# A change to a kernel

A Trainium2 kernel in Tile. Each change is traced through the code before it is run; then its result is given, and at the end why.

## The kernel

This version passes the check below.

~~~python
from contextlib import ExitStack
import concourse.bass as bass
import concourse.tile as tile
from concourse import mybir
from concourse.masks import make_identity
from concourse._compat import with_exitstack
F32 = mybir.dt.float32
U8 = mybir.dt.uint8
AF = mybir.ActivationFunctionType
ALU = mybir.AluOpType
AX = mybir.AxisListType
PSUM = bass.MemoryType.PSUM
P = 128
NEG = -1.0e30
@with_exitstack
def kernel_body(
    ctx: ExitStack,
    tc: tile.TileContext,
    x: bass.AP,
    adj: bass.AP,
    map_w: bass.AP,
    map_wT: bass.AP,
    map_b: bass.AP,
    q_wT: bass.AP,
    q_b: bass.AP,
    k_wT: bass.AP,
    k_b: bass.AP,
    gcn_w: bass.AP,
    gcn_b: bass.AP,
    gcn_WT: bass.AP,
    wq: bass.AP,
    wk: bass.AP,
    wv: bass.AP,
    wo: bass.AP,
    bo: bass.AP,
    out: bass.AP,
):
    nc = tc.nc
    B, S, D = x.shape
    KC = D // P
    DK = 64
    H0 = D // DK
    PR = H0 // 2
    INNER = wq.shape[1]
    H1 = INNER // DK
    IC = INNER // P
    G = 2
    T = G * S
    NB = B // G
    SCALE = 1.0 / 8.0
    const = ctx.enter_context(tc.tile_pool(name="const", bufs=1))
    ps = ctx.enter_context(tc.tile_pool(name="ps", bufs=2, space=PSUM))
    ps2 = ctx.enter_context(tc.tile_pool(name="ps2", bufs=3, space=PSUM))
    def mm_bank(name):
        return ps.tile([P, 512], F32, tag="bank", name=name)
    ident = const.tile([P, P], F32, name="ident")
    make_identity(nc, ident)
    mhalf = const.tile([P, G * H0], F32, name="mhalf")
    nc.gpsimd.memset(mhalf, -0.5)
    w_map = const.tile([P, KC, D], F32, name="w_map")
    w_q = const.tile([P, KC, D], F32, name="w_q")
    w_k = const.tile([P, KC, D], F32, name="w_k")
    w_g = const.tile([P, KC, D], F32, name="w_g")
    w_q1 = const.tile([P, KC, INNER], F32, name="w_q1")
    w_k1 = const.tile([P, KC, INNER], F32, name="w_k1")
    w_v1 = const.tile([P, KC, INNER], F32, name="w_v1")
    w_o1 = const.tile([P, IC, D], F32, name="w_o1")
    b_m = const.tile([P, D], F32, name="b_m")
    b_g = const.tile([P, D], F32, name="b_g")
    b_o = const.tile([P, D], F32, name="b_o")
    b_q = const.tile([P, KC], F32, name="b_q")
    b_k = const.tile([P, KC], F32, name="b_k")
    nc.sync.dma_start(out=w_map, in_=map_wT.rearrange("(c p) o -> p c o", p=P))
    nc.sync.dma_start(out=b_m, in_=map_b[None, :].broadcast_to([P, D]))
    nc.scalar.dma_start(out=b_o, in_=bo[None, :].broadcast_to([P, D]))
    nc.scalar.dma_start(out=w_q1, in_=wq.rearrange("(c p) o -> p c o", p=P))
    nc.scalar.dma_start(out=w_k1, in_=wk.rearrange("(c p) o -> p c o", p=P))
    nc.scalar.dma_start(out=w_v1, in_=wv.rearrange("(c p) o -> p c o", p=P))
    nc.scalar.dma_start(out=w_o1, in_=wo.rearrange("(c p) o -> p c o", p=P))
    nc.vector.tensor_scalar_mul(w_q1, w_q1, SCALE)
    with tc.tile_pool(name="prep", bufs=1) as prep:
        mw = prep.tile([P, KC, D], F32, name="mw")
        nc.sync.dma_start(out=mw, in_=map_w.rearrange("(c p) i -> p c i", p=P))
        bm_col = prep.tile([P, KC], F32, name="bm_col")
        nc.sync.dma_start(out=bm_col, in_=map_b.rearrange("(c p) -> p c", p=P))
        for nm, srcT, bias, w_dst, b_dst, sc in (
            ("q", q_wT, q_b, w_q, b_q, SCALE),
            ("k", k_wT, k_b, w_k, b_k, 1.0),
        ):
            wT = prep.tile([P, KC, D], F32, name=f"wT_{nm}")
            nc.sync.dma_start(out=wT, in_=srcT.rearrange("(c p) o -> p c o", p=P))
            b_col = prep.tile([P, KC], F32, name=f"b_col_{nm}")
            nc.sync.dma_start(out=b_col, in_=bias.rearrange("(c p) -> p c", p=P))
            for ic in range(KC):
                pw = mm_bank(f"pw_{nm}_{ic}")
                for dc in range(KC):
                    nc.tensor.matmul(
                        pw,
                        lhsT=mw[:, dc, ic * P : (ic + 1) * P],
                        rhs=wT[:, dc, :],
                        start=(dc == 0),
                        stop=(dc == KC - 1),
                    )
                nc.scalar.mul(w_dst[:, ic, :], pw, sc)
            pb = mm_bank(f"pb_{nm}")
            for oc in range(KC):
                for dc in range(KC):
                    nc.tensor.matmul(
                        pb[:, oc : oc + 1],
                        lhsT=wT[:, dc, oc * P : (oc + 1) * P],
                        rhs=bm_col[:, dc : dc + 1],
                        start=(dc == 0),
                        stop=(dc == KC - 1),
                    )
            nc.vector.tensor_add(b_dst, pb[:, :KC], b_col)
            if sc != 1.0:
                nc.vector.tensor_scalar_mul(b_dst, b_dst, sc)
        gw = prep.tile([P, KC, D], F32, name="gw")
        nc.sync.dma_start(out=gw, in_=gcn_w.rearrange("(c p) i -> p c i", p=P))
        gb_col = prep.tile([P, KC], F32, name="gb_col")
        nc.sync.dma_start(out=gb_col, in_=gcn_b.rearrange("(c p) -> p c", p=P))
        bd = prep.tile([P, P], F32, name="bd")
        nc.vector.memset(bd, 0.0)
        for j in range(2):
            nc.sync.dma_start(out=bd[j * DK : (j + 1) * DK, j * DK : (j + 1) * DK], in_=gcn_WT)
        gb_wide = prep.tile([P, KC, P], F32, name="gb_wide")
        nc.vector.tensor_copy(gb_wide, gb_col[:, :, None].broadcast_to([P, KC, P]))
        for ic in range(KC + 1):
            pg = mm_bank(f"pg_{ic}")
            for c in range(KC):
                nc.tensor.matmul(
                    pg[:, c * P : (c + 1) * P],
                    lhsT=gw[:, c, ic * P : (ic + 1) * P] if ic < KC else gb_wide[:, c, :],
                    rhs=bd,
                    start=True,
                    stop=True,
                )
            nc.scalar.copy(w_g[:, ic, :] if ic < KC else b_g, pg)
    keep4 = ctx.enter_context(tc.tile_pool(name="keep4", bufs=4))
    keep3 = ctx.enter_context(tc.tile_pool(name="keep3", bufs=3))
    keep2 = ctx.enter_context(tc.tile_pool(name="keep2", bufs=2))
    work3 = ctx.enter_context(tc.tile_pool(name="work3", bufs=3))
    work2 = ctx.enter_context(tc.tile_pool(name="work2", bufs=2))
    small = ctx.enter_context(tc.tile_pool(name="small", bufs=6))
    W = DK + 2
    sems = []
    for i in range(2):
        t = const.tile([P, G, H0, W], F32, name=f"sem{i}")
        nc.vector.memset(t[:, :, :, DK:], 1.0)
        sems.append(t)
    def rsqrt(dst, src, n, floor, eps):
        op, by = (ALU.max, floor) if eps is None else (ALU.add, eps)
        nc.vector.tensor_scalar(dst, src, by, None, op)
        nc.gpsimd.tensor_tensor(dst, dst, mhalf[:, :n], ALU.pow)
    def normed(xg, nm):
        st = small.tile([P, nc.vector.BN_STATS_DIM], F32, tag="st", name=f"st_{nm}")
        nc.vector.bn_stats(st, xg)
        mv = small.tile([P, nc.vector.BN_AGGR_DIM], F32, tag="mv", name=f"mv_{nm}")
        nc.vector.bn_aggr(mv, st)
        rstd = small.tile([P, 1], F32, tag="rstd", name=f"rstd_{nm}")
        rsqrt(rstd, mv[:, 1:2], 1, None, 1e-5)
        hn = work3.tile([P, D], F32, tag="hn", name=f"hn_{nm}")
        nc.vector.tensor_scalar(hn, xg, mv[:, 0:1], rstd, ALU.subtract, ALU.mult)
        return hn
    def transposed(src, dst, relu, nm):
        pt = ps2.tile([P, G, KC, S], F32, tag="two", name=f"pt_{nm}")
        for g in range(G):
            for c in range(KC):
                nc.tensor.transpose(pt[:, g, c, :], src[g][:, c * P : (c + 1) * P], ident)
        if relu:
            nc.scalar.activation(dst, pt, AF.Relu)
        else:
            nc.scalar.copy(dst, pt)
    class Block:
        def __init__(self, b):
            self.b = b
            self.f = {}
        def cols(self, g):
            return slice(g * S, (g + 1) * S)
        def load(self):
            b = self.b
            self.xt = keep4.tile([P, G, D], F32, tag="xt", name=f"xt_{b}")
            nc.sync.dma_start(out=self.xt, in_=x[b * G : (b + 1) * G].rearrange("g s d -> s g d"))
            self.at = keep2.tile([P, G, S], U8, tag="at", name=f"at_{b}")
            nc.sync.dma_start(out=self.at, in_=adj[b * G : (b + 1) * G].rearrange("g s t -> s g t"))
        def masks(self):
            b = self.b
            self.neg1 = keep4.tile([P, G, S], F32, tag="neg1", name=f"neg1_{b}")
            nc.vector.tensor_scalar(self.neg1, self.at, 0.0, NEG, ALU.is_equal, ALU.mult)
            self.neg0 = keep2.tile([P, G, S], F32, tag="neg0", name=f"neg0_{b}")
            nc.vector.tensor_scalar(self.neg0, self.at, 0.0, NEG, ALU.not_equal, ALU.mult)
            self.free0 = keep2.tile([P, G], F32, tag="free0", name=f"free0_{b}")
            nc.vector.tensor_scalar(self.free0, self.at[:, :, 0], 0.0, None, ALU.is_equal)
        def norm0(self, g):
            self.f["hn0", g] = normed(self.xt[:, g, :], f"0_{self.b}_{g}")
        def h0(self):
            self.hT = keep2.tile([P, G, KC, S], F32, tag="hT", name=f"hT_{self.b}")
            transposed([self.f["hn0", g] for g in range(G)], self.hT, True, f"h0_{self.b}")
        def m(self, g):
            b = self.b
            pm = mm_bank(f"pm_{b}_{g}")
            for c in range(KC):
                nc.tensor.matmul(
                    pm,
                    lhsT=self.hT[:, g, c, :],
                    rhs=w_map[:, c, :],
                    start=(c == 0),
                    stop=(c == KC - 1),
                )
            m = work2.tile([P, D], F32, tag="m", name=f"m_{b}_{g}")
            nc.vector.tensor_add(m, pm, b_m)
            n = work3.tile([P, D], F32, tag="n", name=f"n_{b}_{g}")
            nc.scalar.activation(n, m, AF.Square)
            rn = small.tile([P, H0], F32, tag="rn", name=f"rn_{b}_{g}")
            nc.vector.tensor_reduce(rn, n.rearrange("p (h d) -> p h d", d=DK), AX.X, ALU.add)
            rsqrt(rn, rn, H0, 1e-16, None)
            nc.gpsimd.tensor_tensor(
                n.rearrange("p (h d) -> p h d", d=DK),
                m.rearrange("p (h d) -> p h d", d=DK),
                rn[:, :, None].broadcast_to([P, H0, DK]),
                ALU.mult,
            )
            self.f["n", g] = n
        def nT_of(self):
            self.nT = keep2.tile([P, G, PR, S], F32, tag="nT", name=f"nT_{self.b}")
            transposed([self.f["n", g] for g in range(G)], self.nT, False, f"n_{self.b}")
        def qk(self, nm, w, bias, half):
            if half == 0:
                self.f[nm] = keep2.tile([P, KC, T], F32, tag=nm, name=f"{nm}_{self.b}")
            pq = mm_bank(f"p{nm}_{self.b}_{half}").rearrange("p (c t) -> p c t", t=T)
            for j in range(2):
                oc = 2 * half + j
                for c in range(KC):
                    nc.tensor.matmul(
                        pq[:, j, :],
                        lhsT=w[:, c, oc * P : (oc + 1) * P],
                        rhs=self.hT[:, :, c, :],
                        start=(c == 0),
                        stop=(c == KC - 1),
                    )
            nc.vector.tensor_add(
                self.f[nm][:, 2 * half : 2 * half + 2, :],
                pq,
                bias[:, 2 * half : 2 * half + 2, None].broadcast_to([P, 2, T]),
            )
        def q0(self, half):
            self.qk("qT", w_q, b_q, half)
        def k0(self, half):
            self.qk("kT", w_k, b_k, half)
        def sem(self, g):
            pv = mm_bank(f"pv_{self.b}_{g}")
            for c in range(KC):
                nc.tensor.matmul(
                    pv,
                    lhsT=self.hT[:, g, c, :],
                    rhs=w_g[:, c, :],
                    start=(c == 0),
                    stop=(c == KC - 1),
                )
            nc.vector.tensor_add(
                sems[self.b % 2][:, g, :, :DK],
                pv.rearrange("p (h d) -> p h d", d=DK),
                b_g.rearrange("p (h d) -> p h d", d=DK),
            )
        def pairs(self, dst, lT, rT):
            for p in range(dst.shape[2]):
                for par in range(2):
                    rows = slice(par * DK, (par + 1) * DK)
                    nc.tensor.matmul(
                        dst[:, par, p, :], lhsT=lT(rows, p), rhs=rT(rows, p), start=True, stop=True
                    )
        def scores0(self, g):
            b, f, cols = self.b, self.f, self.cols(g)
            psc = ps2.tile([P, 2, PR, S], F32, tag="two", name=f"psc_{b}_{g}")
            self.pairs(psc, lambda r, p: f["qT"][r, p, cols], lambda r, p: f["kT"][r, p, cols])
            s = work3.tile([P, H0, S], F32, tag="s", name=f"s_{b}_{g}")
            nc.vector.tensor_add(
                s,
                psc.rearrange("p a c t -> p (a c) t"),
                self.neg0[:, g, None, :].broadcast_to([P, H0, S]),
            )
            mx = small.tile([P, H0], F32, tag="mx", name=f"mx_{b}_{g}")
            nc.vector.tensor_reduce(mx, s, AX.X, ALU.max, negate=True)
            z = small.tile([P, H0], F32, tag="z", name=f"z_{b}_{g}")
            f["s", g], f["mx", g], f["z", g] = s, mx, z
        def exps0(self, g, part):
            s, mx, z = (self.f[k, g] for k in ("s", "mx", "z"))
            for i in range(part * PR, (part + 1) * PR):
                h = 2 * (i % PR) + i // PR
                nc.scalar.activation(
                    s[:, i, :], s[:, i, :], AF.Exp, bias=mx[:, i : i + 1], accum_out=z[:, h : h + 1]
                )
        def near(self, g):
            b, f = self.b, self.f
            nT = self.nT
            pc = ps2.tile([P, 2, PR, S], F32, tag="two", name=f"pc_{b}_{g}")
            self.pairs(pc, lambda r, p: nT[r, g, p, :], lambda r, p: nT[r, g, p, :])
            s = f["s", g]
            nc.vector.scalar_tensor_tensor(
                s, pc.rearrange("p a c t -> p (a c) t"), 0.1, s, ALU.is_gt, ALU.mult
            )
        def near_T(self, g):
            pt = ps2.tile([P, H0, S], F32, tag="two", name=f"pt_{self.b}_{g}")
            for i in range(H0):
                nc.tensor.transpose(pt[:, i, :], self.f["s", g][:, i, :], ident)
            nearT = work2.tile([P, H0, S], F32, tag="nearT", name=f"nearT_{self.b}_{g}")
            nc.scalar.copy(nearT, pt)
            self.f["nearT", g] = nearT
        def mix0(self, g):
            b, f = self.b, self.f
            po = ps2.tile([P, H0, S], F32, tag="two", name=f"po_{b}_{g}")
            for h in range(H0):
                for half in range(2):
                    rows = slice(half * DK, (half + 1) * DK)
                    nc.tensor.matmul(
                        po[rows, h, :W],
                        lhsT=f["nearT", g][:, (h % 2) * PR + h // 2, rows],
                        rhs=sems[b % 2][:, g, h, :],
                        start=True,
                        stop=True,
                    )
            r = small.tile([P, H0], F32, tag="r", name=f"r_{b}_{g}")
            nc.vector.tensor_add(r, po[:, :, DK], f["z", g])
            nc.vector.reciprocal(r, r)
            if g == 0:
                self.x1 = keep2.tile([P, G, D], F32, tag="x1", name=f"x1_{b}")
            x1 = self.x1[:, g, :]
            nc.vector.scalar_tensor_tensor(
                x1.rearrange("p (h d) -> p h d", d=DK),
                po[:, :, :DK],
                self.free0[:, g : g + 1],
                r[:, :, None].broadcast_to([P, H0, DK]),
                ALU.mult,
                ALU.mult,
            )
            nc.vector.scalar_tensor_tensor(x1, x1, 0.0, self.xt[:, g, :], ALU.max, ALU.add)
            f["hn1", g] = normed(x1, f"1_{b}_{g}")
            nc.gpsimd.tensor_add(x1, x1, b_o)
        def h1(self):
            self.h1T = keep2.tile([P, G, KC, S], F32, tag="h1T", name=f"h1T_{self.b}")
            transposed([self.f["hn1", g] for g in range(G)], self.h1T, True, f"h1_{self.b}")
        def qk1(self, nm, w):
            pq = mm_bank(f"p{nm}_{self.b}").rearrange("p (c t) -> p c t", t=T)
            for oc in range(IC):
                for c in range(KC):
                    nc.tensor.matmul(
                        pq[:, oc, :],
                        lhsT=w[:, c, oc * P : (oc + 1) * P],
                        rhs=self.h1T[:, :, c, :],
                        start=(c == 0),
                        stop=(c == KC - 1),
                    )
            self.f[nm] = keep2.tile([P, IC, T], F32, tag=nm, name=f"{nm}_{self.b}")
            nc.scalar.copy(self.f[nm], pq)
        def q1(self):
            self.qk1("q1", w_q1)
        def k1(self):
            self.qk1("k1", w_k1)
        def v1(self):
            pv = mm_bank(f"pv1_{self.b}").rearrange("p (g o) -> p g o", g=G)
            for g in range(G):
                for c in range(KC):
                    nc.tensor.matmul(
                        pv[:, g, :],
                        lhsT=self.h1T[:, g, c, :],
                        rhs=w_v1[:, c, :],
                        start=(c == 0),
                        stop=(c == KC - 1),
                    )
            self.f["v1"] = keep2.tile([P, G, INNER], F32, tag="v1", name=f"v1_{self.b}")
            nc.scalar.copy(self.f["v1"], pv)
        def scores1(self):
            b, f = self.b, self.f
            pp = ps2.tile([P, 2, G, IC, S], F32, tag="two", name=f"ps1_{b}")
            for g in range(G):
                cols = self.cols(g)
                self.pairs(
                    pp[:, :, g, :, :],
                    lambda r, p: f["q1"][r, p, cols],
                    lambda r, p: f["k1"][r, p, cols],
                )
            s = work2.tile([P, 2, G, IC, S], F32, tag="s1", name=f"s1_{b}")
            for g in range(G):
                nc.vector.tensor_add(
                    s[:, :, g, :, :],
                    pp[:, :, g, :, :],
                    self.neg1[:, g, None, None, :].broadcast_to([P, 2, IC, S]),
                )
            mx = small.tile([P, 2, G, IC], F32, tag="mx1", name=f"mx1_{b}")
            nc.vector.tensor_reduce(mx, s, AX.X, ALU.max, negate=True)
            f["s1"], f["mx1"] = s, mx
            f["z1"] = small.tile([P, 2, G, IC], F32, tag="z1", name=f"z1_{b}")
        def exps1(self, g):
            s, mx, z = (self.f[k] for k in ("s1", "mx1", "z1"))
            for par in range(2):
                for c in range(IC):
                    nc.scalar.activation(
                        s[:, par, g, c, :],
                        s[:, par, g, c, :],
                        AF.Exp,
                        bias=mx[:, par, g, c : c + 1],
                        accum_out=z[:, par, g, c : c + 1],
                    )
        def weights1(self):
            s, z = self.f["s1"], self.f["z1"]
            nc.vector.reciprocal(z, z)
            for par in range(2):
                nc.gpsimd.tensor_tensor(
                    s[:, par],
                    s[:, par],
                    z[:, par, :, :, None].broadcast_to([P, G, IC, S]),
                    ALU.mult,
                )
        def attn_T(self):
            pt = ps2.tile([P, 2, G, IC, S], F32, tag="two", name=f"pt1_{self.b}")
            for par in range(2):
                for g in range(G):
                    for c in range(IC):
                        nc.tensor.transpose(
                            pt[:, par, g, c, :], self.f["s1"][:, par, g, c, :], ident
                        )
            aT = work2.tile([P, 2, G, IC, S], F32, tag="aT", name=f"aT_{self.b}")
            nc.scalar.copy(aT, pt)
            self.f["aT"] = aT
        def mix1(self):
            po = mm_bank(f"po1_{self.b}").rearrange("p (g c t) -> p g c t", g=G, t=S)
            for g in range(G):
                for h in range(H1):
                    par, c = h % 2, h // 2
                    nc.tensor.matmul(
                        po[par * DK : (par + 1) * DK, g, c, :],
                        lhsT=self.f["v1"][:, g, h * DK : (h + 1) * DK],
                        rhs=self.f["aT"][:, par, g, c, :],
                        start=True,
                        stop=True,
                    )
            oT = work2.tile([P, G, IC, S], F32, tag="oT", name=f"oT_{self.b}")
            nc.scalar.copy(oT, po)
            self.f["oT"] = oT
        def project(self, g):
            b = self.b
            py = mm_bank(f"py_{b}_{g}")
            for c in range(IC):
                nc.tensor.matmul(
                    py,
                    lhsT=self.f["oT"][:, g, c, :],
                    rhs=w_o1[:, c, :],
                    start=(c == 0),
                    stop=(c == IC - 1),
                )
            y = work2.tile([P, D], F32, tag="y", name=f"y_{b}_{g}")
            nc.vector.tensor_add(y, py, self.x1[:, g, :])
            nc.sync.dma_start(out=out[b * G + g], in_=y)
    TURN = (
        (-2, "load"),
        (0, "m", 0),
        (1, "scores0", 0),
        (1, "scores0", 1),
        (0, "m", 1),
        (1, "exps0", 0, 0),
        (2, "q1"),
        (1, "exps0", 0, 1),
        (2, "k1"),
        (1, "exps0", 1, 0),
        (2, "v1"),
        (1, "exps0", 1, 1),
        (1, "near", 0),
        (1, "near", 1),
        (2, "scores1"),
        (0, "q0", 0),
        (0, "nT_of"),
        (2, "exps1", 0),
        (0, "q0", 1),
        (1, "near_T", 0),
        (1, "near_T", 1),
        (2, "exps1", 1),
        (2, "weights1"),
        (0, "k0", 0),
        (-1, "masks"),
        (-1, "norm0", 0),
        (0, "k0", 1),
        (2, "attn_T"),
        (-1, "norm0", 1),
        (0, "sem", 0),
        (1, "mix0", 0),
        (1, "mix0", 1),
        (2, "mix1"),
        (0, "sem", 1),
        (-1, "h0"),
        (2, "project", 0),
        (2, "project", 1),
        (1, "h1"),
    )
    blocks = {}
    def block(b):
        if b not in blocks:
            blocks[b] = Block(b)
        return blocks[b]
    for b in range(2):
        block(b).load()
    block(0).masks()
    for g in range(G):
        block(0).norm0(g)
    block(0).h0()
    for turn in range(NB + 2):
        for back, step, *args in TURN:
            b = turn - back
            if 0 <= b < NB:
                getattr(block(b), step)(*args)
        blocks.pop(turn - 2, None)
def kernel(**inputs):
    import numpy as np
    import concourse.bacc as bacc
    from concourse.bass_utils import run_bass_kernel_spmd
    def l0(name):
        return np.asarray(inputs["L0_gnn_" + name])
    def l1(name):
        return np.asarray(inputs["L1_gnn_" + name])
    given = {
        "x": np.asarray(inputs["x"]),
        "adj": np.asarray(inputs["adj"]),
        "map_w": l0("map_w"),
        "map_wT": l0("map_w").T,
        "map_b": l0("map_b"),
        "q_wT": l0("q_w").T,
        "q_b": l0("q_b"),
        "k_wT": l0("k_w").T,
        "k_b": l0("k_b"),
        "gcn_w": l0("gcn_map_w"),
        "gcn_b": l0("gcn_map_b"),
        "gcn_WT": l0("gcn_W").T,
        "wq": l1("Wq"),
        "wk": l1("Wk"),
        "wv": l1("Wv"),
        "wo": l1("Wo"),
        "bo": l1("bo"),
    }
    nc = bacc.Bacc("TRN2", target_bir_lowering=False, num_devices=1)
    arrays, args = {}, []
    for name, a in given.items():
        a = np.ascontiguousarray(a)
        arrays[f"in_{name}"] = a
        args.append(
            nc.dram_tensor(f"in_{name}", a.shape, mybir.dt.from_np(a.dtype), kind="ExternalInput").ap()
        )
    args.append(nc.dram_tensor("out_0", given["x"].shape, F32, kind="ExternalOutput").ap())
    with tile.TileContext(nc) as tc:
        kernel_body(tc, *args)
    r = run_bass_kernel_spmd(nc, [arrays], core_ids=[0])
    return r.results[0]["out_0"]
~~~

## The check

Each version is built for the chip and then run in the instruction-level simulator with its race detector on. The run must end, and the outputs must be finite and agree with the reference within bounds. A version can fail by a data race, a semaphore race, a deadlock, NaN or inf, wrong values, a read of memory that it has not written, or a refusal by the build. The simulator fills memory that was never written with NaN and refuses most reads of bytes that still belong to an earlier tile. Tile gives a tile its slot at its first write; tiles of one tag take their slots in the order in which the code first writes them, while other ready work may be reordered; a deadlock over slots is found when the kernel is built. The race detector takes semaphore waits and drains, with what follows from them, as order. Queue order serves between TensorE's matmuls and transposes, except in the row-tile case below; on another engine it does not order a compute instruction's write after an earlier compute instruction's read, whatever the distance. It also counts as data races, when nothing orders them, two engines on one PSUM bank and 32-partition quadrant, reads included; two matmuls from different row tiles of one tiling mode into one bank and quadrant; and two Pool instructions in which different Q7 cores both read or both write the same 16 partitions, the cores being counted from each operand's start partition. A wait on an engine's compute instruction covers its earlier compute instructions. Most reads of SBUF or PSUM bytes last written under another tensor's name are refused, padding included.

## Change 1, to the kernel above

~~~diff
--- before.py
+++ after.py
@@ -148,29 +148,25 @@
         t = const.tile([P, G, H0, W], F32, name=f"sem{i}")
         nc.vector.memset(t[:, :, :, DK:], 1.0)
         sems.append(t)
-    def rsqrt(dst, src, n, floor, eps):
-        op, by = (ALU.max, floor) if eps is None else (ALU.add, eps)
-        nc.vector.tensor_scalar(dst, src, by, None, op)
-        nc.gpsimd.tensor_tensor(dst, dst, mhalf[:, :n], ALU.pow)
-    def normed(xg, nm):
+    def stats(xg, nm):
         st = small.tile([P, nc.vector.BN_STATS_DIM], F32, tag="st", name=f"st_{nm}")
         nc.vector.bn_stats(st, xg)
         mv = small.tile([P, nc.vector.BN_AGGR_DIM], F32, tag="mv", name=f"mv_{nm}")
         nc.vector.bn_aggr(mv, st)
         rstd = small.tile([P, 1], F32, tag="rstd", name=f"rstd_{nm}")
-        rsqrt(rstd, mv[:, 1:2], 1, None, 1e-5)
+        nc.vector.tensor_scalar(rstd, mv[:, 1:2], 1e-5, None, ALU.add)
+        nc.gpsimd.tensor_tensor(rstd, rstd, mhalf[:, :1], ALU.pow)
+        return mv, rstd
+    def normed(xg, mv, rstd, nm):
         hn = work3.tile([P, D], F32, tag="hn", name=f"hn_{nm}")
         nc.vector.tensor_scalar(hn, xg, mv[:, 0:1], rstd, ALU.subtract, ALU.mult)
         return hn
-    def transposed(src, dst, relu, nm):
+    def transposed(src, nm):
         pt = ps2.tile([P, G, KC, S], F32, tag="two", name=f"pt_{nm}")
         for g in range(G):
             for c in range(KC):
                 nc.tensor.transpose(pt[:, g, c, :], src[g][:, c * P : (c + 1) * P], ident)
-        if relu:
-            nc.scalar.activation(dst, pt, AF.Relu)
-        else:
-            nc.scalar.copy(dst, pt)
+        return pt
     class Block:
         def __init__(self, b):
             self.b = b
@@ -185,17 +181,21 @@
             nc.sync.dma_start(out=self.at, in_=adj[b * G : (b + 1) * G].rearrange("g s t -> s g t"))
         def masks(self):
             b = self.b
+            self.neg0 = keep2.tile([P, G, S], F32, tag="neg0", name=f"neg0_{b}")
+            nc.gpsimd.tensor_scalar(self.neg0, self.at, 0.0, NEG, ALU.is_gt, ALU.mult)
             self.neg1 = keep4.tile([P, G, S], F32, tag="neg1", name=f"neg1_{b}")
-            nc.vector.tensor_scalar(self.neg1, self.at, 0.0, NEG, ALU.is_equal, ALU.mult)
-            self.neg0 = keep2.tile([P, G, S], F32, tag="neg0", name=f"neg0_{b}")
-            nc.vector.tensor_scalar(self.neg0, self.at, 0.0, NEG, ALU.not_equal, ALU.mult)
+            nc.gpsimd.tensor_scalar(self.neg1, self.at, 0.0, NEG, ALU.is_equal, ALU.mult)
             self.free0 = keep2.tile([P, G], F32, tag="free0", name=f"free0_{b}")
-            nc.vector.tensor_scalar(self.free0, self.at[:, :, 0], 0.0, None, ALU.is_equal)
+            nc.gpsimd.tensor_scalar(self.free0, self.at[:, :, 0], 0.0, None, ALU.is_equal)
+        def stats0(self, g):
+            self.f["st0", g] = stats(self.xt[:, g, :], f"0_{self.b}_{g}")
         def norm0(self, g):
-            self.f["hn0", g] = normed(self.xt[:, g, :], f"0_{self.b}_{g}")
+            self.f["hn0", g] = normed(self.xt[:, g, :], *self.f["st0", g], f"0_{self.b}_{g}")
         def h0(self):
+            self.f["ph0"] = transposed([self.f["hn0", g] for g in range(G)], f"h0_{self.b}")
+        def h0_out(self):
             self.hT = keep2.tile([P, G, KC, S], F32, tag="hT", name=f"hT_{self.b}")
-            transposed([self.f["hn0", g] for g in range(G)], self.hT, True, f"h0_{self.b}")
+            nc.scalar.activation(self.hT, self.f["ph0"], AF.Relu)
         def m(self, g):
             b = self.b
             pm = mm_bank(f"pm_{b}_{g}")
@@ -207,26 +207,33 @@
                     start=(c == 0),
                     stop=(c == KC - 1),
                 )
-            m = work2.tile([P, D], F32, tag="m", name=f"m_{b}_{g}")
-            nc.vector.tensor_add(m, pm, b_m)
-            n = work3.tile([P, D], F32, tag="n", name=f"n_{b}_{g}")
-            nc.scalar.activation(n, m, AF.Square)
-            rn = small.tile([P, H0], F32, tag="rn", name=f"rn_{b}_{g}")
-            nc.vector.tensor_reduce(rn, n.rearrange("p (h d) -> p h d", d=DK), AX.X, ALU.add)
-            rsqrt(rn, rn, H0, 1e-16, None)
+            self.f["pm", g] = pm
+        def m_out(self, g):
+            m = work2.tile([P, D], F32, tag="m", name=f"m_{self.b}_{g}")
+            nc.vector.tensor_add(m, self.f["pm", g], b_m)
+            self.f["m", g] = m
+        def squares(self, g):
+            n = work3.tile([P, D], F32, tag="n", name=f"n_{self.b}_{g}")
+            nc.scalar.activation(n, self.f["m", g], AF.Square)
+            self.f["n", g] = n
+        def norms(self, g):
+            n = self.f["n", g].rearrange("p (h d) -> p h d", d=DK)
+            rn = small.tile([P, H0], F32, tag="rn", name=f"rn_{self.b}_{g}")
+            nc.vector.tensor_reduce(rn, n, AX.X, ALU.add)
+            nc.vector.tensor_scalar(rn, rn, 1e-16, None, ALU.max)
+            nc.gpsimd.tensor_tensor(rn, rn, mhalf[:, :H0], ALU.pow)
             nc.gpsimd.tensor_tensor(
-                n.rearrange("p (h d) -> p h d", d=DK),
-                m.rearrange("p (h d) -> p h d", d=DK),
+                n,
+                self.f["m", g].rearrange("p (h d) -> p h d", d=DK),
                 rn[:, :, None].broadcast_to([P, H0, DK]),
                 ALU.mult,
             )
-            self.f["n", g] = n
         def nT_of(self):
+            self.f["pn"] = transposed([self.f["n", g] for g in range(G)], f"n_{self.b}")
+        def nT_out(self):
             self.nT = keep2.tile([P, G, PR, S], F32, tag="nT", name=f"nT_{self.b}")
-            transposed([self.f["n", g] for g in range(G)], self.nT, False, f"n_{self.b}")
-        def qk(self, nm, w, bias, half):
-            if half == 0:
-                self.f[nm] = keep2.tile([P, KC, T], F32, tag=nm, name=f"{nm}_{self.b}")
+            nc.scalar.copy(self.nT, self.f["pn"])
+        def qk(self, nm, w, half):
             pq = mm_bank(f"p{nm}_{self.b}_{half}").rearrange("p (c t) -> p c t", t=T)
             for j in range(2):
                 oc = 2 * half + j
@@ -238,15 +245,24 @@
                         start=(c == 0),
                         stop=(c == KC - 1),
                     )
+            self.f["p", nm, half] = pq
+        def qk_out(self, nm, bias, half):
+            if half == 0:
+                self.f[nm] = keep2.tile([P, KC, T], F32, tag=nm, name=f"{nm}_{self.b}")
+            pq = self.f["p", nm, half]
             nc.vector.tensor_add(
                 self.f[nm][:, 2 * half : 2 * half + 2, :],
                 pq,
                 bias[:, 2 * half : 2 * half + 2, None].broadcast_to([P, 2, T]),
             )
         def q0(self, half):
-            self.qk("qT", w_q, b_q, half)
+            self.qk("qT", w_q, half)
+        def q0_out(self, half):
+            self.qk_out("qT", b_q, half)
         def k0(self, half):
-            self.qk("kT", w_k, b_k, half)
+            self.qk("kT", w_k, half)
+        def k0_out(self, half):
+            self.qk_out("kT", b_k, half)
         def sem(self, g):
             pv = mm_bank(f"pv_{self.b}_{g}")
             for c in range(KC):
@@ -257,6 +273,9 @@
                     start=(c == 0),
                     stop=(c == KC - 1),
                 )
+            self.f["pv", g] = pv
+        def sem_out(self, g):
+            pv = self.f["pv", g]
             nc.vector.tensor_add(
                 sems[self.b % 2][:, g, :, :DK],
                 pv.rearrange("p (h d) -> p h d", d=DK),
@@ -273,16 +292,23 @@
             b, f, cols = self.b, self.f, self.cols(g)
             psc = ps2.tile([P, 2, PR, S], F32, tag="two", name=f"psc_{b}_{g}")
             self.pairs(psc, lambda r, p: f["qT"][r, p, cols], lambda r, p: f["kT"][r, p, cols])
+            f["psc", g] = psc
+        def scores0_out(self, g):
+            b, f = self.b, self.f
+            psc = f["psc", g]
             s = work3.tile([P, H0, S], F32, tag="s", name=f"s_{b}_{g}")
             nc.vector.tensor_add(
                 s,
                 psc.rearrange("p a c t -> p (a c) t"),
                 self.neg0[:, g, None, :].broadcast_to([P, H0, S]),
             )
+            f["s", g] = s
+        def max0(self, g):
+            b, f = self.b, self.f
             mx = small.tile([P, H0], F32, tag="mx", name=f"mx_{b}_{g}")
-            nc.vector.tensor_reduce(mx, s, AX.X, ALU.max, negate=True)
+            nc.vector.tensor_reduce(mx, f["s", g], AX.X, ALU.max, negate=True)
             z = small.tile([P, H0], F32, tag="z", name=f"z_{b}_{g}")
-            f["s", g], f["mx", g], f["z", g] = s, mx, z
+            f["mx", g], f["z", g] = mx, z
         def exps0(self, g, part):
             s, mx, z = (self.f[k, g] for k in ("s", "mx", "z"))
             for i in range(part * PR, (part + 1) * PR):
@@ -295,7 +321,9 @@
             nT = self.nT
             pc = ps2.tile([P, 2, PR, S], F32, tag="two", name=f"pc_{b}_{g}")
             self.pairs(pc, lambda r, p: nT[r, g, p, :], lambda r, p: nT[r, g, p, :])
-            s = f["s", g]
+            f["pc", g] = pc
+        def near_out(self, g):
+            s, pc = self.f["s", g], self.f["pc", g]
             nc.vector.scalar_tensor_tensor(
                 s, pc.rearrange("p a c t -> p (a c) t"), 0.1, s, ALU.is_gt, ALU.mult
             )
@@ -303,8 +331,10 @@
             pt = ps2.tile([P, H0, S], F32, tag="two", name=f"pt_{self.b}_{g}")
             for i in range(H0):
                 nc.tensor.transpose(pt[:, i, :], self.f["s", g][:, i, :], ident)
+            self.f["pnear", g] = pt
+        def near_T_out(self, g):
             nearT = work2.tile([P, H0, S], F32, tag="nearT", name=f"nearT_{self.b}_{g}")
-            nc.scalar.copy(nearT, pt)
+            nc.scalar.copy(nearT, self.f["pnear", g])
             self.f["nearT", g] = nearT
         def mix0(self, g):
             b, f = self.b, self.f
@@ -319,6 +349,10 @@
                         start=True,
                         stop=True,
                     )
+            f["po", g] = po
+        def mix0_out(self, g):
+            b, f = self.b, self.f
+            po = f["po", g]
             r = small.tile([P, H0], F32, tag="r", name=f"r_{b}_{g}")
             nc.vector.tensor_add(r, po[:, :, DK], f["z", g])
             nc.vector.reciprocal(r, r)
@@ -334,11 +368,17 @@
                 ALU.mult,
             )
             nc.vector.scalar_tensor_tensor(x1, x1, 0.0, self.xt[:, g, :], ALU.max, ALU.add)
-            f["hn1", g] = normed(x1, f"1_{b}_{g}")
+        def stats1(self, g):
+            self.f["st1", g] = stats(self.x1[:, g, :], f"1_{self.b}_{g}")
+        def norm1(self, g):
+            x1 = self.x1[:, g, :]
+            self.f["hn1", g] = normed(x1, *self.f["st1", g], f"1_{self.b}_{g}")
             nc.gpsimd.tensor_add(x1, x1, b_o)
         def h1(self):
+            self.f["ph1"] = transposed([self.f["hn1", g] for g in range(G)], f"h1_{self.b}")
+        def h1_out(self):
             self.h1T = keep2.tile([P, G, KC, S], F32, tag="h1T", name=f"h1T_{self.b}")
-            transposed([self.f["hn1", g] for g in range(G)], self.h1T, True, f"h1_{self.b}")
+            nc.scalar.activation(self.h1T, self.f["ph1"], AF.Relu)
         def qk1(self, nm, w):
             pq = mm_bank(f"p{nm}_{self.b}").rearrange("p (c t) -> p c t", t=T)
             for oc in range(IC):
@@ -350,8 +390,10 @@
                         start=(c == 0),
                         stop=(c == KC - 1),
                     )
+            self.f["p", nm] = pq
+        def qk1_out(self, nm):
             self.f[nm] = keep2.tile([P, IC, T], F32, tag=nm, name=f"{nm}_{self.b}")
-            nc.scalar.copy(self.f[nm], pq)
+            nc.vector.tensor_copy(self.f[nm], self.f["p", nm])
         def q1(self):
             self.qk1("q1", w_q1)
         def k1(self):
@@ -367,8 +409,10 @@
                         start=(c == 0),
                         stop=(c == KC - 1),
                     )
+            self.f["pv1"] = pv
+        def v1_out(self):
             self.f["v1"] = keep2.tile([P, G, INNER], F32, tag="v1", name=f"v1_{self.b}")
-            nc.scalar.copy(self.f["v1"], pv)
+            nc.vector.tensor_copy(self.f["v1"], self.f["pv1"])
         def scores1(self):
             b, f = self.b, self.f
             pp = ps2.tile([P, 2, G, IC, S], F32, tag="two", name=f"ps1_{b}")
@@ -379,6 +423,10 @@
                     lambda r, p: f["q1"][r, p, cols],
                     lambda r, p: f["k1"][r, p, cols],
                 )
+            f["ps1"] = pp
+        def scores1_out(self):
+            b, f = self.b, self.f
+            pp = f["ps1"]
             s = work2.tile([P, 2, G, IC, S], F32, tag="s1", name=f"s1_{b}")
             for g in range(G):
                 nc.vector.tensor_add(
@@ -419,8 +467,10 @@
                         nc.tensor.transpose(
                             pt[:, par, g, c, :], self.f["s1"][:, par, g, c, :], ident
                         )
+            self.f["pa"] = pt
+        def attn_T_out(self):
             aT = work2.tile([P, 2, G, IC, S], F32, tag="aT", name=f"aT_{self.b}")
-            nc.scalar.copy(aT, pt)
+            nc.scalar.copy(aT, self.f["pa"])
             self.f["aT"] = aT
         def mix1(self):
             po = mm_bank(f"po1_{self.b}").rearrange("p (g c t) -> p g c t", g=G, t=S)
@@ -434,8 +484,10 @@
                         start=True,
                         stop=True,
                     )
+            self.f["po1"] = po
+        def mix1_out(self):
             oT = work2.tile([P, G, IC, S], F32, tag="oT", name=f"oT_{self.b}")
-            nc.scalar.copy(oT, po)
+            nc.scalar.copy(oT, self.f["po1"])
             self.f["oT"] = oT
         def project(self, g):
             b = self.b
@@ -448,48 +500,90 @@
                     start=(c == 0),
                     stop=(c == IC - 1),
                 )
+            self.f["py", g] = py
+        def project_out(self, g):
+            b = self.b
             y = work2.tile([P, D], F32, tag="y", name=f"y_{b}_{g}")
-            nc.vector.tensor_add(y, py, self.x1[:, g, :])
+            nc.vector.tensor_add(y, self.f["py", g], self.x1[:, g, :])
             nc.sync.dma_start(out=out[b * G + g], in_=y)
     TURN = (
         (-2, "load"),
         (0, "m", 0),
+        (2, "h1"),
+        (0, "m_out", 0),
+        (0, "squares", 0),
+        (2, "h1_out"),
         (1, "scores0", 0),
         (1, "scores0", 1),
         (0, "m", 1),
+        (1, "scores0_out", 0),
+        (1, "scores0_out", 1),
+        (1, "max0", 0),
+        (0, "norms", 0),
         (1, "exps0", 0, 0),
+        (1, "max0", 1),
         (2, "q1"),
+        (0, "m_out", 1),
+        (0, "squares", 1),
         (1, "exps0", 0, 1),
+        (0, "norms", 1),
         (2, "k1"),
+        (2, "qk1_out", "q1"),
         (1, "exps0", 1, 0),
         (2, "v1"),
+        (2, "qk1_out", "k1"),
         (1, "exps0", 1, 1),
+        (-1, "masks"),
         (1, "near", 0),
         (1, "near", 1),
         (2, "scores1"),
+        (2, "v1_out"),
+        (1, "near_out", 0),
+        (1, "near_out", 1),
         (0, "q0", 0),
+        (2, "scores1_out"),
         (0, "nT_of"),
+        (0, "q0_out", 0),
         (2, "exps1", 0),
+        (0, "nT_out"),
+        (2, "exps1", 1),
+        (2, "weights1"),
         (0, "q0", 1),
         (1, "near_T", 0),
         (1, "near_T", 1),
-        (2, "exps1", 1),
-        (2, "weights1"),
+        (0, "q0_out", 1),
+        (1, "near_T_out", 0),
+        (1, "near_T_out", 1),
+        (-1, "stats0", 0),
+        (-1, "stats0", 1),
         (0, "k0", 0),
-        (-1, "masks"),
+        (2, "attn_T"),
+        (0, "k0_out", 0),
+        (2, "attn_T_out"),
+        (0, "k0", 1),
         (-1, "norm0", 0),
-        (0, "k0", 1),
-        (2, "attn_T"),
         (-1, "norm0", 1),
         (0, "sem", 0),
+        (0, "k0_out", 1),
         (1, "mix0", 0),
         (1, "mix0", 1),
         (2, "mix1"),
+        (0, "sem_out", 0),
+        (2, "mix1_out"),
+        (1, "mix0_out", 0),
+        (1, "mix0_out", 1),
         (0, "sem", 1),
         (-1, "h0"),
+        (0, "sem_out", 1),
+        (-1, "h0_out"),
         (2, "project", 0),
+        (1, "stats1", 0),
+        (1, "stats1", 1),
+        (2, "project_out", 0),
         (2, "project", 1),
-        (1, "h1"),
+        (1, "norm1", 0),
+        (2, "project_out", 1),
+        (1, "norm1", 1),
     )
     blocks = {}
     def block(b):
@@ -500,14 +594,17 @@
         block(b).load()
     block(0).masks()
     for g in range(G):
+        block(0).stats0(g)
         block(0).norm0(g)
     block(0).h0()
-    for turn in range(NB + 2):
-        for back, step, *args in TURN:
-            b = turn - back
-            if 0 <= b < NB:
-                getattr(block(b), step)(*args)
-        blocks.pop(turn - 2, None)
+    block(0).h0_out()
+    with tc.manual_schedule():
+        for turn in range(NB + 2):
+            for back, step, *args in TURN:
+                b = turn - back
+                if 0 <= b < NB:
+                    getattr(block(b), step)(*args)
+            blocks.pop(turn - 2, None)
 def kernel(**inputs):
     import numpy as np
     import concourse.bacc as bacc
~~~

### Trace

1. The hunks in order.
   - `rsqrt` is folded into `stats` (small tags st, mv, rstd). `normed` keeps only the hn write (work3). `transposed` returns its PSUM tile (tag two).
   - `masks` moves from `nc.vector` to `nc.gpsimd`. neg0 comes first and uses `is_gt`; then neg1 (keep4) and free0 (keep2, [P, G]).
   - `stats0`, `norm0`, `h0` and `h0_out` are split.
   - `m` becomes `m`, `m_out`, `squares`, `norms` (tags bank, m, n, rn).
   - `nT_of`/`nT_out`, `q0`/`q0_out`, `k0`/`k0_out` and `sem`/`sem_out` separate the PE part from the evacuation.
   - `scores0`/`scores0_out`/`max0`, `near`/`near_out`, `near_T`/`near_T_out` and `mix0`/`mix0_out` do the same, with `stats1`, `norm1`, `h1`, `h1_out` split off.
   - `qk1_out` and `v1_out` evacuate on vector instead of scalar. `scores1_out`, `attn_T_out`, `mix1_out` and `project_out` are split off.
   - TURN is rewritten: h1 runs at back 2, and masks at back -1 sits between exps0 and near.
   - The main loop is wrapped in `with tc.manual_schedule():`.

2. Engine legality of new operands. `nc.gpsimd.tensor_scalar(self.neg0, self.at, ...)` reads U8 in SBUF and writes F32 in SBUF; no PSUM is involved. For U8, `is_gt 0` equals `not_equal 0`, so values hold. `nc.vector.tensor_copy(self.f[nm], self.f["p", nm])` has one PSUM input and an SBUF output, which the Trainium skill allows VectorE. All Pool operands start at partition 0, so each Q7 core keeps its own 16 partitions. These close.

3. Tag "bank", 2 slots, a full turn: does any allocation find both slots held by tiles whose readers come later in code?
   - pm0 is freed by m_out 0. pm1 and pq1 are then live; m_out 1 precedes k1, `qk1_out q1` precedes v1, `qk1_out k1` and v1_out precede q0 0.
   - q0 0, q0 1 and k0 0 each have their `_out` before the next allocation.
   - k0 1 and sem 0 are live; k0_out 1 precedes mix1. sem_out 0 and mix1_out precede sem 1.
   - sem_out 1 precedes project 0, and project_out 0 precedes project 1.
   No allocation looks forward. Closed.

4. Tag "two", 3 slots: ph1 (h1_out); psc0 and psc1 (both scores0_out); pc0, pc1 and ps1, exactly 3. near_out 0 and 1 and scores1_out all precede nT_of. pn is freed by nT_out before near_T 0 and 1; both outs precede attn_T; attn_T_out precedes mix0 0 and 1; both mix0_out precede h0; h0_out precedes the next turn's h1. The maximum is 3, and it closes.

5. work3 and work2 tags. hn has 3 slots: norm0 0 and 1 are read by h0 before norm1 0 and 1, and those two are read by the next turn's h1 before its norm0. n: two per turn, read by nT_of. s: two per turn, last read by near_T. m, nearT, s1, aT, oT and y have their last readers before the second next write. small, 6 slots, holds at most a few live tiles of each tag. These close.

6. keep4 tags. xt: at load of b+2 in turn b, live are b+2, b+1, b and b-1, the last read by mix0_out; four slots. neg1: masks(b+1) in turn b has b, b-1 and b-2 live, the last read by `scores1_out` afterwards; four slots. Closed.

7. keep2 tags other than free0. `at`: load(b+2) comes after masks(b), issued in turn b-1. hT: b+1 is written in turn b, when only b is in use. qT, kT and nT: written in turn b, with the b-1 readers (scores0, near) in that turn and 2 slots. neg0: masks(b+1) in turn b; neg0_{b-1} was last read by `scores0_out`, which is earlier in TURN, so only b is live. x1: allocated by mix0_out(b-1) while x1_{b-2} is read until project_out; two slots. These close.

8. free0, keep2, 2 slots. It is written in `masks`: `nc.gpsimd.tensor_scalar(self.free0, self.at[:, :, 0], ...)`. It is read in mix0_out: `self.free0[:, g : g + 1]`. By hand:
   - prologue: free0_0 takes slot 0;
   - turn 0: `(-1, "masks")` writes free0_1, slot 1;
   - turn 1: masks of block 2 writes free0_2, which needs slot 0. free0_0 is still to be read by mix0_out(0, 0) and (0, 1), which stand later in turn 1.
   - middle turn b: free0_{b-1} and free0_b are live when free0_{b+1} is written. Three are needed and there are two.
   So the first write of free0_2 waits for a Vector instruction of mix0_out(block 0, g=1).

9. Does that wait resolve because Pool is a separate engine? Under `tc.manual_schedule()` the name and the hand-interleaved TURN indicate that code order is queue order. Pool's next work after masks(2) in turn 1 is the `pow` of `stats(...)` for `stats0` of block 2: `nc.gpsimd.tensor_tensor(rstd, rstd, mhalf[:, :1], ALU.pow)`. ScalarE, VectorE and GpSimdE queues are strict FIFO by the Trainium skill ("PSUM — Partial Sum Buffer"), so that pow sits behind the blocked write. Vector then reaches `(-1, "norm0", 0)`, whose `tensor_scalar(hn, xg, mv[:, 0:1], rstd, ...)` waits for that pow. `(1, "mix0_out", 0)` comes after norm0 on Vector. The cycle is: free0_2 write, after mix0_out(0); mix0_out(0), behind norm0(2) on Vector; norm0(2), after pow on Pool; pow, behind the free0_2 write. It closes on itself.

10. A second cycle exists from turn 2. `weights1` multiplies on Pool after masks; `attn_T` on PE needs it, and mix0 follows attn_T on PE. TensorE matmuls run in program order, so mix0 cannot overtake. Even an allocator that walks code order would find no free slot at the free0_2 write.

11. Why did the older order get by? There too masks preceded mix0, with the same 2 slots. The loop was outside manual_schedule, and Tile could issue other ready work, such as norm0 and mix0, while the free0_2 write waited for its slot. That freedom is what the new context removes.

12. Is NB large enough? The cycle needs block 2, so NB >= 3, that is B >= 6. B is not printed. A pipeline with five blocks in flight and four-slot tags suggests more than two.

13. Remaining places. sems: sem_out(b) writes `sems[b % 2]`, while mix0(b-1) reads the other one. In `pairs`, row tiles go to separate banks, since par selects the outer half of a 4 KiB tile. In norm1, x1 is changed by `tensor_add` after hn reads it and before the next turn's project_out. Nothing here fails earlier.

14. Weighing. PSUM rotation, values and races all close. The one fault is free0: three live blocks over two slots, with the release issued after the waiting write under a fixed order. It is met on every schedule that keeps code order, at block 2, and should be found at build. The remaining doubt is whether manual_schedule really fixes the order, and the size of B. The forecast is a deadlock over the slots of free0.

Verdict before the run: it deadlocks (chance of passing: 7 in 100).

### Result

The version deadlocked.

~~~text
DeadlockException: Deadlock detected!
Tile xt_4_715 (needed by I-716, InstDMACopy from kernel.py::179) is waiting for a slot of tag 'xt' of pool 'keep4' (bufs=4); all of that tag's slots are held by xt_0_255, xt_1_259, xt_2_300, xt_3_432.
Tile free0_2_512 (needed by I-513, InstTensorScalarPtr from kernel.py::189) is waiting for a slot of tag 'free0' of pool 'keep2' (bufs=2); all of that tag's slots are held by free0_0_267, free0_1_336.
Tile pv_1_1_678 (needed by I-679, InstMatmult from kernel.py::269) is waiting for a slot of tag 'bank' of pool 'ps' (bufs=2); all of that tag's slots are held by pkT_1_1_613, pv_1_0_626.
If the tiles on a line above must be live at the same time, raise bufs= for their tag or give some of them another tag.
  line 644, in kernel: with tile.TileContext(nc) as tc:
~~~

## Trying a fix

Step 8 found this: the waiting `free0_2_512` is the write it names, and `free0_0_267` and `free0_1_336` fill its two slots. `xt_4_715` and `pv_1_1_678` wait downstream. The repair here supplies a third slot; `keep3` has three and leaves the order alone.

~~~diff
--- before.py
+++ after.py
@@ -186,5 +186,5 @@
             self.neg1 = keep4.tile([P, G, S], F32, tag="neg1", name=f"neg1_{b}")
             nc.gpsimd.tensor_scalar(self.neg1, self.at, 0.0, NEG, ALU.is_equal, ALU.mult)
-            self.free0 = keep2.tile([P, G], F32, tag="free0", name=f"free0_{b}")
+            self.free0 = keep3.tile([P, G], F32, tag="free0", name=f"free0_{b}")
             nc.gpsimd.tensor_scalar(self.free0, self.at[:, :, 0], 0.0, None, ALU.is_equal)
         def stats0(self, g):
~~~

At `masks(b+1)` only `free0_{b-1}` and `free0_b` are still needed, so three slots leave one free, and `free0_{b-2}` was last read a turn earlier. The `xt` and `bank` waits should clear with it. With D = 512 and INNER = 256, SBUF use comes to about 212,100 of about 212,800 bytes per partition; the extra slot adds 32. The risks are that tight total and a fault at run time that the failed build hid. Chance of passing: 88 in 100.

The patched version passed the check.

The pass confirms that a third slot for `free0` ends the deadlock, and that the `xt` and `bank` waits were only its followers. The patch cures the fault: the new order and every overlap stay, and the cost is one more small slot. The byte total in the forecast was not printed by any run, though the build shows that the tiles fit. The patched version was not run on a chip. No other tag needs mending.

## Why change 1 failed

The rule is the check's own: a tile takes its slot at its first write, so that write waits while all slots of its tag hold tiles still to be read. It cannot end when the releasing read depends on work queued behind the write.

The kernel before the change had the same two slots and also wrote masks before `mix0`. There Tile was free to move other ready work ahead of the waiting write. That `with tc.manual_schedule():` takes this freedom away is inferred from the result.

On a chip. The build stops while the instructions are being ordered, so no program exists and nothing reaches a chip.

The trace in hindsight. The forecast of a deadlock was right. Steps 8 and 9 decided it, and they hold.

Steps 9 and 11 rested on a guess that `manual_schedule` keeps code order; the result supports it. Step 12 left B open: `xt_4` is a tile of block 4, so NB is at least 5 and B at least 10.

The cycle of step 10, through `weights1` and `attn_T`, is real for `free0_3` with two slots, but the order already fails at `free0_2` in turn 1. It is the same shortage, and the patched version removes it with the third slot. Steps 3, 4 and 6 found `bank`, `two` and `xt` sufficient, and the patched version passes with them unchanged.

To carry over. When a software-pipelined loop is put under a fixed instruction order, count for each tag the tiles still to be read at the point of each new first write. Add the tile being written. Where the count exceeds `bufs`, check whether the releasing read stands later in code and depends on work queued behind that write.
